# A change to a kernel

A Trainium2 kernel in raw Bass. Each change is traced through the code before it is run; then its result is given, and at the end why.

## The inputs

From the reference program:

~~~python
kernel_name = 'mk_macaron_d2_jaxref_r4_e44e8f'
~~~

The reference program's inputs, by name, type and shape:

~~~text
L0_attn_x: float32 [2, 2048, 256]
L0_attn_Wq: float32 [256, 256]
L0_attn_Wk: float32 [256, 256]
L0_attn_Wv: float32 [256, 256]
L0_attn_Wff: float32 [256, 256]
L0_attn_bff: float32 [256]
L0_ffn_gate_w: float32 [6, 256]
L0_ffn_gate_b: float32 [6]
L0_ffn_ew1: float32 [6, 256, 256]
L0_ffn_ew2: float32 [6, 256, 256]
L0_ffn_ew3: float32 [6, 256, 256]
L0_ffn_fc1: float32 [256, 256]
L0_ffn_fc2: float32 [256, 256]
L0_ffn_fc3: float32 [256, 256]
L1_attn_w_q: float32 [256, 256]
L1_attn_w_k: float32 [256, 256]
L1_attn_w_v: float32 [256, 256]
L1_attn_w_o: float32 [256, 256]
L1_attn_rel_emb: float32 [65, 16]
L1_ffn_wf: float32 [256, 256]
L1_ffn_uf: float32 [256, 256]
L1_ffn_bf: float32 [256]
L1_ffn_wi: float32 [256, 256]
L1_ffn_ui: float32 [256, 256]
L1_ffn_bi: float32 [256]
L1_ffn_wc: float32 [256, 256]
L1_ffn_uc: float32 [256, 256]
L1_ffn_bc: float32 [256]
L1_ffn_wo: float32 [256, 256]
L1_ffn_uo: float32 [256, 256]
L1_ffn_bo: float32 [256]
L1_ffn_in_c: float32 [256]
~~~

## The kernel

This version passes the check below. Parts that the changes do not touch are left out, as marked.

~~~python
from contextlib import ExitStack
import numpy as np
import concourse.bass as bass
from concourse import mybir
ALU = mybir.AluOpType
ACT = mybir.ActivationFunctionType
F32 = mybir.dt.float32
BF16 = mybir.dt.bfloat16
F32R = mybir.dt.float32r
AX_X = mybir.AxisListType.X
P = 128
D = 256
C = D // P
NB, S = 2, 2048
TOK = NB * S
TT = TOK // P
BLK = 512
TB = BLK // P
# ... lines 19 to 21 left out
H, DH = 16, 16
HC = P // DH
# ... lines 24 to 26 left out
        self.nc, self.io = nc, io
# ... lines 28 to 35 left out
        first = [n for n in nums if n - 1 not in nums]
        after = [n + 1 for n in nums if n + 1 not in nums]
# ... lines 38 to 47 left out
    def sb(name, shape, dt=F32):
        return ctx.enter_context(nc.sbuf_tensor(name, shape, dt))
    k.X = sb("X", [P, TT, D])
    k.xn = sb("xn", [P, 2, TB, D])
# ... lines 52 to 55 left out
    k.psum = ctx.enter_context(nc.psum_tensor("psum", [P, 8, BLK], F32))
# ... lines 57 to 59 left out
    def sb(name, shape):
        return ctx.enter_context(k.nc.sbuf_tensor(f"{name}{n}", shape, F32))
# ... lines 62 to 70 left out
        self.xn = sem("ln_xn")
# ... lines 72 to 113 left out
        for half in range(2):
            body(it * 2 + half, half, False)
    for half in range(2):
# ... lines 117 to 121 left out
        for half in range(2):
            body(it * 2 + half, half, False)
    for half in range(2):
# ... lines 125 to 127 left out
        for half in range(2):
            body(it * 2 + half, half, 2)
    for half in range(2):
        body(blocks - 2 + half, half, 1 - half)
def load_stage(k, ctx):
    nc, io = k.nc, k.io
# ... lines 134 to 146 left out
def moe_stage(k, ctx, run):
    nc, io = k.nc, k.io
    sem = lambda name: k.semaphore(f"moe{run}_{name}")
    with ExitStack() as local:
        def sb(name, shape, dt=F32):
            return local.enter_context(nc.sbuf_tensor(f"moe{run}_{name}", shape, dt))
        NW = 3 * C * D
# ... lines 154 to 176 left out
        s_w = sem("weights")
# ... lines 178 to 196 left out
        with nc.Block() as block:
            @block.sync
            def _(sp):
                sp.wait_ge(s_zero, 1)
                sp.dma_start(gwT[:, :, :], io["gwT"][:, :, :]).then_inc(s_w, 16)
                sp.dma_start(gb[:, :], io["gb"][:, :]).then_inc(s_w, 16)
                sp.dma_start(tie[:, :], io["tie"][:, :]).then_inc(s_w, 16)
                for e in range(E + 1):
# ... lines 205 to 212 stand in the diff
                ln.pool_rstd(pool, 0, 0)
                def blockwise(n, half, last):
# ... lines 215 to 223 left out
            def _(pe):
                def transpose(n, half, c):
                    if c == 0:
                        pe.wait_ge(ln.xn, n + 1)
# ... lines 228 to 331 left out
            def _(dve):
# ... lines 333 to 394 left out
                def split(e):
                    dve.wait_ge(w_hi, e + 1)
                    part = slice(e * NW, (e + 1) * NW)
# ... lines 398 to 400 left out
                dve.wait_ge(s_w, 16 * 3)
# ... lines 402 to 423 left out
NH = NB * H
KT = S // P
QB = S // BLK
REL = 32
BAND = REL + P
SKEW = BAND + 1
NEG = -1e18
GROUP = 4
VW = DH + 1
VP = 32
def batch(n):
    return n // (NBLK // NB)
def within(n):
    return n % (NBLK // NB)
# ... lines 438 to 444 stand in the diff
    k.RD = dram(k, "reciprocals", (NH, S))
# ... lines 446 to 461 stand in the diff
    with ExitStack() as local:
        def sb(name, shape, dt=F32):
            return local.enter_context(nc.sbuf_tensor(f"qkvc_{name}", shape, dt))
        NW = 3 * C * D
        HW = H // 2 * REL
# ... lines 467 to 471 left out
        cs = sb("rope", [P, 2, S])
# ... lines 473 to 476 left out
        hmask = sb("hmask", [P, HC])
# ... lines 478 to 482 left out
        s_w = sem("weights")
# ... lines 484 to 496 left out
        W_DMAS = 5
        with nc.Block() as block:
            @block.sync
            def _(sp):
                sp.dma_start(w_in[:, :], io["attn1_w"][:, 0:NW]).then_inc(s_w, 16)
                sp.dma_start(cs[:, :, :], io["rope"][:, :, :]).then_inc(s_w, 16)
                sp.dma_start(hmask[:, :], io["hmask"][:, :]).then_inc(s_w, 16)
                sp.dma_start(relt[:, :, :], io["relT"][:, :, :]).then_inc(s_w, 16)
                row = io["rel"][0:1, :].unsqueeze(1).to_broadcast([P, H, DH])
                sp.dma_start(rel0row[:, :, :], row).then_inc(s_w, 16)
                def store(n, u):
                    kind, e = u // 2, u % 2
                    sp.wait_ge(lo_ready, n * NU + u + 1)
                    dst = k.QC[kind][:, e, bass.ds(batch(n) * H, H), :, bass.ds(within(n) * BLK, BLK)]
                    sp.dma_start(dst.rearrange("t h p c -> (h p) t c"), parts[:, u, :, :].bitcast(F32)).then_inc(s_parts[u], 16)
                def store_rel(n, half):
                    sp.wait_ge(b_free, 2 + n * 2 + 2)
                    dst = k.TD[bass.ds(batch(n) * H, H), :, bass.ds(within(n) * TB, TB), :].rearrange("h p t j -> p h (t j)")
# ... lines 515 to 707 left out
PARTS_ROWS = 3 * DH
TILE_ROWS = 64
FULL_BANKS = 3
WIDE = 2 * BLK
# ... lines 712 to 715 left out
def qkv_full_stage(k, ctx, V):
    nc, io = k.nc, k.io
    sem = lambda name: k.semaphore(f"qkvf_{name}")
    with ExitStack() as local:
        def sb(name, shape, dt=F32):
            return local.enter_context(nc.sbuf_tensor(f"qkvf_{name}", shape, dt))
        NW = 3 * C * D
# ... lines 723 to 729 left out
        s_w = sem("weights")
# ... lines 731 to 743 left out
                def store(n, u):
                    kind, m = u // C, u % C
                    sp.wait_ge(lo_ready, CREDIT + n * NU + u + 1)
                    dst = k.QF[kind][:, bass.ds(batch(n) * D + m * P, P), bass.ds(within(n) * BLK, BLK)]
                    sp.dma_start(dst.rearrange("t p c -> p t c"), parts[:, u, :, :].bitcast(F32)).then_inc(s_parts[u], 16)
# ... lines 749 to 871 left out
def heads_full_stage(k, ctx, V):
    nc, io = k.nc, k.io
    sem = lambda name: k.semaphore(f"full_{name}")
    with ExitStack() as local:
        def sb(name, shape, dt=F32):
            return local.enter_context(nc.sbuf_tensor(f"full_{name}", shape, dt))
# ... lines 878 to 881 left out
        osb = sb("out", [P, 2, BLK])
        mx = sb("tops", [P, 2, KT, 2])
        mm = sb("top", [P, 2, KT])
        rows = sb("rows", [KT, 2, P], F32R)
# ... lines 886 to 899 left out
        pv_done = sem("pv_done")
# ... lines 901 to 906 left out
        o_free = sem("o_free")
        o_stored = [sem(f"o_stored{r}") for r in range(2)]
# ... lines 909 to 914 left out
        def segment(q, left):
            out = [(1, (q + 1) % 4, p) for p in range(AHEAD, SEG)] if left else []
            if left > 1:
                out += [(2, (q + 2) % 4, p) for p in range(AHEAD) if p != ROW_AT]
            return out
        ROW_KT = (SEG - AHEAD + ROW_AT) // 2 - 1
        with nc.Block() as block:
            @block.sync
            def _(sp):
                def load(i, q):
                    sp.wait_ge(pv_done, i * KT + KT)
                    row = bass.ds(i * DH, DH)
                    for base in (0, TILE_ROWS):
                        sp.dma_start(q_sb[base:base + 2 * DH, q, :].bitcast(F32), k.QF[0][0:2, row, :]).then_inc(qk_loaded[q], 16)
                        sp.dma_start(q_sb[base + 2 * DH:base + 3 * DH, q, :].bitcast(F32), k.QF[0][0, row, :]).then_inc(qk_loaded[q], 16)
                        sp.dma_start(k_sb[base:base + DH, q, :].bitcast(F32), k.QF[1][0, row, :]).then_inc(qk_loaded[q], 16)
                        sp.dma_start(k_sb[base + DH:base + 3 * DH, q, :].bitcast(F32), k.QF[1][0:2, row, :]).then_inc(qk_loaded[q], 16)
                def row_load(i, q):
                    sp.wait_ge(row_done, 1 + i + 1)
                    for base in (0, TILE_ROWS):
                        at = base + PARTS_ROWS
                        dst = q_sb[at:at + 1, q, :].bitcast(F32)
                        sp.dma_start(dst, rows[:, q % 2, :].bitcast(F32)).then_inc(row_loaded[q], 16)
                def store(j, r):
                    sp.wait_ge(o_free, 1 + j + 1)
                    for b in range(QB):
                        cols = slice(b * BLK, (b + 1) * BLK)
                        sp.dma_start(k.ND[bass.ds(j * DH, DH), cols], osb[32 * b:32 * b + DH, r, :]).then_inc(o_stored[r], 16)
                        sp.dma_start(k.DD[bass.ds(j, 1), cols], osb[32 * b + DH:32 * b + VW, r, :]).then_inc(o_stored[r], 16)
# ... lines 944 to 952 left out
                def body(i, q):
                    load(i + 3, (q + 3) % 4)
                    store(i - 1, (q + 1) % 2)
                    row_load(i + 1, (q + 1) % 4)
# ... lines 957 to 971 left out
                def body(i, q, left):
                    pool.wait_ge(pv_done, PVC + (i - 1) * KT)
                    src = V[:, bass.ds(i // H, 1), bass.ds(i % H, 1), :, :].rearrange("p a b t d -> p (a b t) d")
                    nc.gpsimd.tensor_copy(vh[:, q % 2, :, 0:DH], src).then_inc(vh_ready, 1)
# ... lines 976 to 1057 left out
                def exps(i, q, kt, units):
                    if units[0] == 0:
                        act.wait_ge(pv_done, PVC + i * KT + kt - 3)
                    for n in units:
                        u = kt * NQ + n
                        act.wait_ge(s_ready, i * NS + u + 1)
                        nc.scalar.activation(pT[:, kt % 4, n * BLK:(n + 1) * BLK], k.psum[:, bank(q, u), :],
                                             ACT.Exp).then_inc(p_ready, 1)
# ... lines 1066 to 1068 left out
                def out(i, r):
                    act.wait_ge(pv_done, PVC + (i + 1) * KT)
                    act.wait_ge(o_stored[r], 16 * (1 + 2 * QB * (i // 2)))
                    nc.scalar.copy(osb[:, r, :], k.psum[:, 7, :]).then_inc(o_free, 1)
                row(0, 0)
                exps(0, 0, 0, (0, 1, 2))
                def body(i, q, left):
                    exps(i, q, 0, (3,))
                    for kt in range(1, KT):
                        exps(i, q, kt, range(NQ))
                        if left and kt == ROW_KT + 1:
                            act.wait_ge(row_loaded[(q + 3) % 4], 32 * ((i + 3) // 4 + (q + 3) % 4 // 3))
                            row(i + 1, (q + 1) % 4)
                    if left:
                        exps(i + 1, (q + 1) % 4, 0, (0, 1, 2))
                    out(i, q % 2)
                full_heads_loop(act, body)
            @block.vector
            def _(dve):
# ... lines 1088 to 1113 left out
                def body(i, q, left):
                    for ahead, h, p in segment(q, left):
                        if p == 1 and ahead == 2:
                            top(i + 1, (q + 1) % 4)
                        far(i + ahead, h, p)
                    if left == 1:
                        top(i + 1, (q + 1) % 4)
                full_heads_loop(dve, body)
NSTEP = KT // 2
# ... lines 1123 to 1131 left out
def step_maxima(n):
    small, large = n, KT - 1 - n
    far = lambda t: max(t * P - REL, 0)
    first = min(far(large), WIDE)
# ... lines 1136 to 1138 left out
    at, second = 0, []
    for t, lo, hi, entry in rest:
        second.append((t, lo, hi, at, entry))
        at = BLK if hi - lo <= BLK else hi - lo
# ... lines 1143 to 1151 left out
def heads_causal_stage(k, ctx, V):
    nc, io = k.nc, k.io
    sem = lambda name: k.semaphore(f"causal_{name}")
    with ExitStack() as local:
        def sb(name, shape, dt=F32):
            return local.enter_context(nc.sbuf_tensor(f"causal_{name}", shape, dt))
        q_sb = sb("q", [P, 4, S], F32R)
        k_sb = sb("k", [P, 4, S], F32R)
# ... lines 1160 to 1174 stand in the diff
        SEG = NF + 1
        LOADS = 8
        PVC = 4 * NSTEP
        PC = NS
        UNITS = [step_units(n) for n in range(NSTEP)]
        MAXIMA = [u for n in range(NSTEP) for u in step_maxima(n)]
# ... lines 1181 to 1186 stand in the diff
        const = sem("const")
        s_ready = sem("s_ready")
        p_ready = sem("p_ready")
        pv_done = sem("pv_done")
# ... lines 1191 to 1193 left out
        mm_ready = sem("mm_ready")
        row_ready = sem("row_ready")
# ... lines 1196 to 1202 stand in the diff
            return 4 + (q + u) % FULL_BANKS
        def slot(q, p):
            return 2 * ((q * SEG + p) % 2)
        def far_of(p):
            return p if p < ROW_AT else p - 1
# ... lines 1208 to 1218 stand in the diff
                out += [(2, (q + 2) % 4, p) for p in range(LEAD) if p != ROW_AT]
            return out
        SIDE = (0, 1, 1, 0, 1)
        ROW_STEP = (SEG - LEAD + ROW_AT + 2) // 3 - 1
# ... lines 1223 to 1234 stand in the diff
                        sp.dma_start(q_sb[base:base + 2 * DH, q, :].bitcast(F32), head_rows(slice(0, 2), 0)).then_inc(qk_loaded[q], 16)
# ... lines 1236 to 1247 stand in the diff
                        at = base + PARTS_ROWS
                        dst = q_sb[at:at + 1, q, :].bitcast(F32)
# ... lines 1250 to 1292 stand in the diff
                for q in (2, 3):
                    nc.gpsimd.memset(k_sb[:, q, :].bitcast(F32), 1.0).then_inc(ones, 1)
                pool.wait_ge(const, 1)
                def gather(i, q):
                    pool.wait_ge(pv_done, PVC + (i - 1) * NSTEP)
                    src = V[:, bass.ds(i // H, 1), bass.ds(i % H, 1), :, :].rearrange("p a b t d -> p (a b t) d")
                    nc.gpsimd.tensor_copy(vh[:, q % 2, :, 0:DH], src).then_inc(vh_ready, 1)
                def store_band(i, n):
# ... lines 1301 to 1319 stand in the diff
            @block.tensor
            def _(pe):
                def score(i, q, n, x):
# ... lines 1323 to 1333 left out
                    at = slice(base, base + PARTS_ROWS + 1)
# ... lines 1335 to 1339 left out
                def bias(q, n, x):
                    kt, lo, hi = UNITS[n][x]
                    b = bank(q, n * NU + x)
                    for t, diagonal in unit_bias(UNITS[n][x]):
                        at = (t - lo) * P
# ... lines 1345 to 1352 left out
                def weighted(i, q, n):
                    pe.wait_ge(p_ready, PC + i * NS + (n + 1) * NU)
                    if n == 0:
                        pe.wait_ge(vh_ready, i + 1)
                        pe.wait_ge(o_free, i + 1)
                    for kt in (n, KT - 1 - n):
                        for j in range(QB):
                            tiles = range(kt + (j - kt) % QB, KT, QB)
                            if not tiles:
                                continue
                            first = place(n, tiles[0], kt)
# ... lines 1364 to 1414 left out
                def body(i, q, left):
                    ring = segment(q, left)
                    for n in range(NSTEP):
# ... lines 1418 to 1421 left out
                        more = n + 1 < NSTEP or left
# ... lines 1423 to 1440 left out
            def _(act):
                act.sem_inc(p_ready, PC)
                act.sem_inc(o_free, 1)
                act.sem_inc(row_done, 1)
                def exps(i, q, n, units):
                    if units[0] == 0:
                        act.wait_ge(pv_done, PVC + i * NSTEP + n - 1)
                    for x in units:
                        u = n * NU + x
                        kt, lo, hi = UNITS[n][x]
                        first = place(n, lo, kt)
                        act.wait_ge(s_ready, i * NS + u + 1)
                        dst = pT[:, n % 2, first:first + hi - lo, :].rearrange("p t c -> p (t c)")
                        nc.scalar.activation(dst, k.psum[:, bank(q, u), 0:(hi - lo) * P], ACT.Exp).then_inc(p_ready, 1)
# ... lines 1455 to 1477 stand in the diff
                dve.sem_inc(pv_done, PVC)
                dve.sem_inc(m_free, 2)
                for q in (0, 1):
# ... lines 1481 to 1489 stand in the diff
                    kind, pieces = MAXIMA[u]
                    dve.wait_ge(m_ready, i * NF + u + 1)
# ... lines 1492 to 1494 left out
                            last = nc.vector.reduce_max(mx[:, r, t, entry:entry + 1], both[:, off:off + hi - lo], AX_X)
                    else:
# ... lines 1497 to 1505 stand in the diff
                                                                  bt[:, q, t, c0:BAND], 1.0, -3e38, ALU.add, ALU.max,
                                                                  mx[:, r, t, 2:3])
                    last.then_inc(m_free, 1)
                def tops(i, q, first=False):
# ... lines 1510 to 1513 left out
                    if not first:
                        dve.wait_ge(row_done, i)
                    dve.wait_ge(mm_stored[r], 16 * (i // 2 + 1))
                    nc.vector.tensor_copy(mm[:, r, :], top[:, r, :]).then_inc(mm_ready, 1)
                dve.wait_ge(const, 3)
                for p in range(SEG):
                    if p != ROW_AT:
                        far(0, 0, p, True)
                for p in range(LEAD):
                    if p == 1:
                        tops(0, 0, True)
                    if p != ROW_AT:
                        far(1, 1, p)
                def body(i, q, left):
                    for ahead, h, p in segment(q, left):
                        if p == 1 and ahead == 2:
                            tops(i + 1, (q + 1) % 4)
                        far(i + ahead, h, p)
                    if left == 1:
                        tops(i + 1, (q + 1) % 4)
                full_heads_loop(dve, body)
def alloc_big(k, ctx):
    n = k.scratch = k.scratch + 1
    k.big = ctx.enter_context(k.nc.sbuf_tensor(f"big{n}", [P, 19 * 1024], F32))
def full_attention(k, ctx):
    alloc_full_attention(k, ctx)
    with ExitStack() as local:
        V = local.enter_context(k.nc.sbuf_tensor("full_values", [P, NB, H, KT, DH], F32))
# ... lines 1542 to 1548 left out
def project_full_stage(k, ctx):
    nc, io = k.nc, k.io
    sem = lambda name: k.semaphore(f"proj0_{name}")
    big = k.big
    at = [0]
    def take(n):
        at[0] += n
        return big[:, at[0] - n:at[0]]
    w = take(C * D).rearrange("p (c f) -> p c f", c=C)
    num = take(2 * C * BLK).rearrange("p (r c n) -> p r c n", r=2, c=C)
    rd = take(2 * C * BLK).rearrange("p (r c n) -> p r c n", r=2, c=C)
# ... lines 1560 to 1580 stand in the diff
            sp.dma_start(k.RD.rearrange("i (b c) -> (i b) c", b=QB), rec).then_inc(s_rec, 16)
            sp.wait_ge(s_rec, 32)
            def load(n, half):
                sp.wait_ge(o_ready, (n + 1) * C)
                cols = bass.ds(within(n) * BLK, BLK)
# ... lines 1586 to 1592 stand in the diff
        @block.tensor
        def _(pe):
# ... lines 1595 to 1605 stand in the diff
                    for t2 in range(2):
                        t = 2 * pair + t2
                        for c in range(C):
                            last_mm = nc.tensor.matmul(k.psum[:, 4 + pair, t2 * D:(t2 + 1) * D],
# ... lines 1610 to 1614 left out
        def _(dve):
            dve.sem_inc(o_ready, 2 * C)
            dve.sem_inc(y_free, 2)
            dve.wait_ge(s_rec, 16)
# ... lines 1619 to 1630 stand in the diff
                                            ALU.add).then_inc(s_b, 1)
                    dve.wait_ge(s_b, n * 2 + pair + 1)
                    dve.wait_ge(y_ready, 4 + n * 2 + pair + 1)
                    nc.vector.tensor_tensor(tiles, k.psum[:, 4 + pair, :].rearrange("p (t n) -> p t n", t=2), tiles,
                                            ALU.add).then_inc(y_free, 1)
            looped(dve, NBLK, blockwise)
def project_causal_stage(k, ctx):
    nc, io = k.nc, k.io
    sem = lambda name: k.semaphore(f"proj1_{name}")
    with ExitStack() as local:
        def sb(name, shape, dt=F32):
            return local.enter_context(nc.sbuf_tensor(f"proj1_{name}", shape, dt))
        w = sb("w", [P, C, D])
        num = sb("num", [P, 2, C, BLK])
        rd = sb("recip", [P, 2, C, BLK])
        o = sb("o", [P, 2, C, BLK])
        sm = sb("sum", [P, C, BLK])
        rec = sb("rec", [P, BLK])
# ... lines 1649 to 1653 left out
        jmask = sb("jmask", [P, GROUP])
        dbig = sb("dbig", [P, GROUP, DH])
        s_w, s_rec, s_rc = sem("weights"), sem("recip_dma"), sem("recip")
        s_top = sem("tops")
        s_ld = [sem(f"loaded{r}") for r in range(2)]
# ... lines 1659 to 1664 left out
        o_ready = sem("o_ready")
        y_ready, y_free = sem("y_ready"), sem("y_free")
        W_DMAS = 3 + GROUP
# ... lines 1668 to 1674 stand in the diff
                def band(n, half):
                    sp.wait_ge(tp_ready, (n + 1) * TB)
                    for t in range(TB):
                        tile = bass.DynSlice(batch(n) * H * KT + within(n) * TB + t, H, KT)
                        src = k.PB[tile, 1:1 + P * SKEW].rearrange("h (r c) -> r h c", c=SKEW)[:, :, 0:REL]
                        sp.dma_start(wt[:, half, t, :].rearrange("p (h j) -> p h j", h=H), src).then_inc(s_wt[half], 16)
# ... lines 1681 to 1689 stand in the diff
                wv = io["attn1_w"].rearrange("p (k x) -> p k x", x=C * D)
                sp.dma_start(w[:, :, :].rearrange("p c f -> p (c f)"), wv[:, 3, :]).then_inc(s_w, 16)
                for g in range(GROUP):
                    sp.dma_start(rel[g * REL:(g + 1) * REL, :], io["rel"][1:1 + REL, :]).then_inc(s_w, 16)
                sp.dma_start(rel0[:, :], io["rel"][0:1, :].to_broadcast([P, DH])).then_inc(s_w, 16)
                sp.dma_start(jmask[:, :], io["jmask"][:, :]).then_inc(s_w, 16)
                sp.wait_ge(s_rc, 1)
                sp.dma_start(k.RD.rearrange("i (b c) -> (i b) c", b=QB), rec[:, :]).then_inc(s_rec, 16)
                sp.wait_ge(s_rec, 32)
                load(0, 0)
                band(1, 1)
                load(1, 1)
# ... lines 1702 to 1706 left out
            def _(pe):
                pe.sem_inc(tp_ready, 2 * TB)
                pe.wait_ge(s_w, 16 * W_DMAS)
# ... lines 1710 to 1726 left out
                def out(n, half):
                    pe.wait_ge(o_ready, 2 * C + (n + 1) * C)
                    for pair in range(2):
                        pe.wait_ge(y_free, n * 2 + pair + 1)
                        for t2 in range(2):
                            t = 2 * pair + t2
                            for c in range(C):
                                last = nc.tensor.matmul(k.psum[:, 4 + pair, t2 * D:(t2 + 1) * D],
                                                        o[:, half, c, t * P:(t + 1) * P], w[:, c, :],
                                                        start=(c == 0), stop=(c == C - 1))
                        last.then_inc(y_ready, 1)
# ... lines 1738 to 1749 left out
            def _(act):
# ... lines 1751 to 1754 left out
                def copy(n, t):
                    act.wait_ge(tp_ready, 2 * TB + n * TB + t + 1)
                    if t == 0:
                        act.wait_ge(ex_ready, 2 * C + (n - 1) * C)
                    nc.scalar.copy(wT[:, :, t * P:(t + 1) * P],
                                   k.psum[:, 6 + t % 2, :].rearrange("p (g n) -> p g n", n=P)).then_inc(tp_free, 1)
# ... lines 1761 to 1766 left out
                def blockwise(n, half, left):
                    for t in range(TB):
                        if left > 0:
                            copy(n + 1, t)
# ... lines 1771 to 1774 left out
            def _(dve):
                dve.sem_inc(o_ready, 2 * C)
                dve.sem_inc(y_free, 2)
                def lower(n, half):
                    dve.wait_ge(s_wt[half], 16 * TB * (n // 2 + 1))
                    for t in range(TB):
                        scores = wt[:, half, t, :].rearrange("p (h j) -> p h j", h=H)
# ... lines 1782 to 1788 stand in the diff
                    dve.wait_ge(y_ready, n * 2 + 2)
                    for c in range(C):
                        dve.wait_ge(sum_done, C + n * C + c + 1)
                        nc.vector.tensor_tensor(o[:, half, c, :], sm[:, c, :], rd[:, half, c, :], ALU.mult).then_inc(o_ready, 1)
                def update(n):
                    for pair in range(2):
                        tiles = k.X[:, bass.ds(n * TB + 2 * pair, 2), :]
                        dve.wait_ge(y_ready, 4 + n * 2 + pair + 1)
                        nc.vector.tensor_tensor(tiles, k.psum[:, 4 + pair, :].rearrange("p (t n) -> p t n", t=2), tiles,
# ... lines 1798 to 1801 left out
                dve.wait_ge(s_rec, 16)
                nc.vector.reciprocal(rec[:, :], rec[:, :]).then_inc(s_rc, 1)
                dve.wait_ge(s_w, 16 * W_DMAS)
                nc.vector.tensor_tensor(rel[:, :], rel[:, :], rel0[:, :], ALU.subtract).then_inc(s_rel, 1)
                dve.wait_ge(s_rel, 1)
                nc.vector.tensor_tensor(dbig[:, :, :], rel[:, :].unsqueeze(1).to_broadcast([P, GROUP, DH]),
                                        jmask[:, :].unsqueeze(2).to_broadcast([P, GROUP, DH]), ALU.mult).then_inc(s_rel, 1)
# ... lines 1809 to 1817 left out
def lstm_stage(k, ctx, run):
    nc, io = k.nc, k.io
    sem = lambda name: k.semaphore(f"lstm{run}_{name}")
    big = k.big
    at = [0]
    def take(n):
        at[0] += n
        return big[:, at[0] - n:at[0]]
# ... lines 1826 to 1841 left out
    s_w, s_b0 = sem("weights"), sem("b0")
# ... lines 1843 to 1847 left out
    o_ready = sem("o_ready")
# ... lines 1849 to 2003 left out
    nc, io = k.nc, k.io
# ... lines 2005 to 2025 left out
def causal_attention(k, ctx):
    with ExitStack() as local:
        V = local.enter_context(k.nc.sbuf_tensor("causal_values", [P, NB, H, KT, DH], F32))
# ... lines 2029 to 2033 left out
def lstm(run):
    def stage(k, ctx):
        with ExitStack() as local:
            alloc_scratch(k, local)
            lstm_stage(k, ctx, run)
    return stage
STAGES = [moe(0), full_attention, moe(1), lstm(0), causal_attention, lstm(1)]
def _tables():
    f = np.float32
    inv = (f(1.0) / f(10000.0) ** (np.arange(0, DH, 2, dtype=f) / f(DH))).astype(f)
    ang = np.outer(np.arange(S, dtype=f), inv).astype(f)
    cos, sin = np.cos(ang).astype(f), np.sin(ang).astype(f)
# ... lines 2046 to 2056 stand in the diff
    return np.ascontiguousarray(w.reshape(n, C, P, o).transpose(2, 0, 1, 3).reshape(P, n * C * o))
def kernel(**inputs):
# ... lines 2059 to 2086 left out
    maps, io = {}, {}
# ... lines 2088 to 2090 left out
        io[name] = nc.dram_tensor(f"in_{name}", v.shape, _mybir.dt.from_np(v.dtype), kind="ExternalInput").ap()
# ... lines 2092 to 2095 left out
~~~

## The check

Each version is built for the chip and then run in the instruction-level simulator with its race detector on. The run must end, and the outputs must be finite and agree with the reference within bounds. A version can fail by a data race, a semaphore race, a deadlock, NaN or inf, wrong values, a read of memory that it has not written, or a refusal by the build. The simulator fills memory that was never written with NaN and refuses most reads of bytes that still belong to an earlier tile. The race detector takes semaphore waits and drains, with what follows from them, as order. Queue order serves between TensorE's matmuls and transposes, except in the row-tile case below; on another engine it does not order a compute instruction's write after an earlier compute instruction's read, whatever the distance. It also counts as data races, when nothing orders them, two engines on one PSUM bank and 32-partition quadrant, reads included; two matmuls from different row tiles of one tiling mode into one bank and quadrant; and two Pool instructions in which different Q7 cores both read or both write the same 16 partitions, the cores being counted from each operand's start partition. A wait on an engine's compute instruction covers its earlier compute instructions. Most reads of SBUF or PSUM bytes last written under another tensor's name are refused, padding included.

## Change 1, to the kernel above

~~~diff
--- before.py
+++ after.py
@@ -205,8 +205,6 @@
                     if e >= 2:
                         sp.wait_ge(w_lo, e - 1)
                     sp.dma_start(w_in[:, e % 2, :], io["moe_w"][:, e * NW:(e + 1) * NW]).then_inc(s_in[e % 2], 16)
-                if run == 1:
-                    fill_bias_tiles(k, sp)
             @block.gpsimd
             def _(pool):
                 nc.gpsimd.memset(pT[:, :, :], 0.0).then_inc(s_zero, 1)
@@ -438,7 +436,8 @@
 def dram(k, name, shape, dt=F32):
     return k.nc.dram_tensor(name, shape, dt, kind="Internal").ap()
 HALF = DH // 2
-FILLS = 4
+BIAS_ROW = KT * BAND + 1
+PAIRS = 4
 def alloc_attention(k, ctx):
     k.ND = dram(k, "out_heads", (NH * DH, S))
     k.DD = dram(k, "denominators", (NH, S))
@@ -446,16 +445,9 @@
     k.QC = [dram(k, f"rot_parts{m}", (2, 2, NH, HALF, S)) for m in range(2)]
     k.MD = dram(k, "row_tops", (NH, P, KT))
     k.TD = dram(k, "rel_scores", (NH, P, KT, REL))
-    k.BB = dram(k, "bias_tiles", (NH * KT * P * SKEW + SKEW,))
+    k.BB = dram(k, "bias_tiles", (NH * P * BIAS_ROW + 1,))
+    k.OD = dram(k, "causal_heads", (NH, VW, S))
     k.PB = dram(k, "band_scores", (NH * KT, P * SKEW + 4))
-    k.filled = k.nc.alloc_semaphore(name="bias_filled")
-def fill_bias_tiles(k, sp):
-    n = NH // FILLS
-    for i in range(FILLS):
-        tiles = k.BB[0:NH * KT * P * SKEW].rearrange("(t x) -> t x", x=P * SKEW)
-        dst = tiles[i * n * KT:(i + 1) * n * KT, 0:P * BAND]
-        src = k.io["bias0"][0:1, :].to_broadcast([n * KT, P * BAND])
-        sp.dma_start(dst, src).then_inc(k.filled, 16)
 def qkv_causal_stage(k, ctx, V):
     nc, io = k.nc, k.io
     sem = lambda name: k.semaphore(f"qkvc_{name}")
@@ -1160,15 +1152,19 @@
         bt = sb("bias", [P, 4, KT, BAND])
         pT = sb("probs", [P, 2, KT + 1, P])
         vh = sb("vh", [P, 2, KT, VP])
-        osb = sb("out", [P, 2, BLK])
+        osb = sb("out", [P, BLK])
         mx = sb("tops", [P, 2, KT, 3])
         top = sb("top", [P, 2, KT])
         turn = sb("turn", [P, 2, NSTEP])
         mm = sb("top_short", [P, 2, KT], F32R)
         rows = sb("rows", [KT, 2, P], F32R)
         negI = sb("negident", [P, P])
-        tail = sb("band_tail", [P, 4, BAND])
-        head = k.xn[:, :, :, :].rearrange("p a b c -> p (a b c)")[:, 0:(KT - 4) * BAND].rearrange("p (t c) -> p t c", c=BAND)
+        HALF_ROW = KT // 2 * BAND
+        skew_rows = sb("skew_rows", [P, HALF_ROW + 1])
+        spare = k.xn[:, :, :, :].rearrange("p a b c -> p (a b c)")
+        bands = spare[:, 0:2 * PAIRS * BAND].rearrange("p (t c) -> p t c", c=BAND)
+        compact = spare[:, 2 * PAIRS * BAND:2 * PAIRS * BAND + KT * REL].rearrange("p (t j) -> p t j", j=REL)
+        mask = spare[:, 2 * PAIRS * BAND + KT * REL:(2 * PAIRS + 1) * BAND + KT * REL]
         NU = 5
         NS = NSTEP * NU
         NF = 3 * NSTEP
@@ -1181,6 +1177,10 @@
         assert all(len(u) == NU for u in UNITS)
         qk_loaded = [sem(f"qk_loaded{q}") for q in range(4)]
         bt_loaded = [sem(f"bt_loaded{q}") for q in range(4)]
+        mask_loaded = sem("mask_loaded")
+        mask_set = sem("mask_set")
+        rel_loaded = sem("rel_loaded")
+        spread_done = sem("spread_done")
         skewed = sem("skewed")
         row_loaded = [sem(f"row_loaded{q}") for q in range(4)]
         ones = sem("ones")
@@ -1196,7 +1196,7 @@
         row_done = sem("row_done")
         vh_ready = sem("vh_ready")
         o_free = sem("o_free")
-        o_stored = [sem(f"o_stored{r}") for r in range(2)]
+        o_stored = sem("o_stored")
         mm_stored = [sem(f"mm_stored{r}") for r in range(2)]
         band_stored = [sem(f"band_stored{n}") for n in range(NSTEP)]
         def bank(q, u):
@@ -1208,11 +1208,9 @@
         def place(n, t, kt):
             return t + 1 if kt == n else t - kt
         def band_tile(n, i):
-            o = 2 * n + i
-            return head[:, o, :] if o < KT - 4 else tail[:, o - (KT - 4), :]
+            return bands[:, 2 * (n % PAIRS) + i, :]
         def band_pair(n):
-            o = 2 * n
-            return head[:, o:o + 2, :] if o < KT - 4 else tail[:, o - (KT - 4):o - (KT - 4) + 2, :]
+            return bands[:, 2 * (n % PAIRS):2 * (n % PAIRS) + 2, :]
         def segment(q, left):
             out = [(1, (q + 1) % 4, p) for p in range(LEAD, SEG)] if left else []
             if left > 1:
@@ -1223,12 +1221,21 @@
         with nc.Block() as block:
             @block.sync
             def _(sp):
-                def skew(i):
-                    rows = k.BB[1:1 + NH * KT * P * SKEW].rearrange("(h t p c) -> h t p c", h=NH, t=KT, p=P)
-                    dst = rows[bass.ds(i, 1), :, :, 0:REL].rearrange("a t p j -> p (a t) j")
-                    src = k.TD[bass.ds(i, 1), :, :, :].rearrange("a p t j -> p (a t) j")
-                    sp.dma_start(dst, src).then_inc(skewed, 16)
-                def load(i, q, ahead=True):
+                def load_rel(i):
+                    if not isinstance(i, int) or i > 0:
+                        sp.wait_ge(spread_done, 2 * i)
+                    sp.dma_start(compact[:, :, :], k.TD[bass.ds(i, 1), :, :, :].rearrange("a p t j -> p (a t) j")).then_inc(rel_loaded, 16)
+                def skew(i, part):
+                    sp.wait_ge(spread_done, 2 * i + part + 1)
+                    lines = k.BB[1:1 + NH * P * BIAS_ROW].rearrange("(h p x) -> h p x", h=NH, p=P)
+                    dst = lines[bass.ds(i, 1), :, part * HALF_ROW:(part + 1) * HALF_ROW + part].rearrange("a p x -> (a p) x")
+                    sp.dma_start(dst, skew_rows[:, 0:HALF_ROW + part]).then_inc(skewed, 16)
+                def load_bias(i, q):
+                    sp.wait_ge(skewed, 32 * (i + 1))
+                    heads = k.BB[0:NH * P * BIAS_ROW].rearrange("(h x) -> h x", h=NH)
+                    src = heads[bass.ds(i, 1), 0:P * KT * BAND].rearrange("a (r t c) -> (a r) t c", r=P, c=BAND)
+                    sp.dma_start(bt[:, q, :, :], src).then_inc(bt_loaded[q], 16)
+                def load(i, q):
                     sp.wait_ge(pv_done, i * NSTEP + NSTEP)
                     head_rows = lambda part, x: k.QC[x][part, :, bass.ds(i, 1), :, :]
                     for base in (0, TILE_ROWS):
@@ -1236,12 +1243,6 @@
                         sp.dma_start(q_sb[base + 2 * DH:base + 3 * DH, q, :].bitcast(F32), head_rows(0, 0)).then_inc(qk_loaded[q], 16)
                         sp.dma_start(k_sb[base:base + DH, q, :].bitcast(F32), head_rows(0, 1)).then_inc(qk_loaded[q], 16)
                         sp.dma_start(k_sb[base + DH:base + 3 * DH, q, :].bitcast(F32), head_rows(slice(0, 2), 1)).then_inc(qk_loaded[q], 16)
-                    sp.wait_ge(skewed, 16 * (i + 1))
-                    tiles = k.BB[0:NH * KT * P * SKEW].rearrange("(t x) -> t x", x=P * SKEW)
-                    src = tiles[bass.ds(i * KT, KT), 0:P * BAND]
-                    sp.dma_start(bt[:, q, :, :], src.rearrange("t (r c) -> r t c", c=BAND)).then_inc(bt_loaded[q], 16)
-                    if ahead:
-                        skew(i + 1)
                 def row_load(i, q):
                     sp.wait_ge(row_done, 1 + i + 1)
                     for base in (0, TILE_ROWS):
@@ -1250,43 +1251,65 @@
                         sp.dma_start(dst, rows[:, q % 2, :].bitcast(F32)).then_inc(row_loaded[q], 16)
                     sp.dma_start(k.MD[bass.ds(i, 1), :, :].rearrange("a p t -> (a p) t"),
                                  mm[:, q % 2, :].bitcast(F32)).then_inc(mm_stored[q % 2], 16)
-                def store(j, r):
+                def store(j):
                     sp.wait_ge(o_free, 1 + j + 1)
                     for b in range(QB):
-                        cols = lambda x: x.rearrange("r (b j n) -> r b j n", j=QB, n=P)[:, :, b, :]
-                        blocks = lambda x: x.rearrange("r (b n) -> r b n", n=P)
-                        sp.dma_start(cols(k.ND[bass.ds(j * DH, DH), :]), blocks(osb[32 * b:32 * b + DH, r, :])).then_inc(o_stored[r], 16)
-                        sp.dma_start(cols(k.DD[bass.ds(j, 1), :]), blocks(osb[32 * b + DH:32 * b + VW, r, :])).then_inc(o_stored[r], 16)
+                        dst = k.OD[bass.ds(j, 1), :, :].rearrange("a r (m b n) -> (a r) m b n", b=QB, n=P)[:, :, b, :]
+                        src = osb[32 * b:32 * b + VW, :].rearrange("r (m n) -> r m n", n=P)
+                        sp.dma_start(dst, src).then_inc(o_stored, 16)
+                sp.sem_inc(o_stored, 16 * QB)
                 for r in range(2):
-                    sp.sem_inc(o_stored[r], 16)
                     sp.sem_inc(mm_stored[r], 16)
                 sp.sem_inc(row_loaded[3], 32)
-                sp.wait_ge(k.filled, 16 * FILLS)
-                skew(0)
+                sp.dma_start(mask, io["bias0"][:, :]).then_inc(mask_loaded, 16)
+                load_rel(0)
                 sp.wait_ge(ones, 4)
-                for q in range(3):
-                    load(q, q)
+                load(0, 0)
+                skew(0, 0)
+                skew(0, 1)
+                load_rel(1)
+                load(1, 1)
+                load_bias(0, 0)
+                skew(1, 0)
+                skew(1, 1)
+                load_rel(2)
+                load(2, 2)
+                load_bias(1, 1)
+                skew(2, 0)
+                skew(2, 1)
+                load_rel(3)
+                load_bias(2, 2)
                 row_load(0, 0)
                 load(3, 3)
+                skew(3, 0)
+                skew(3, 1)
+                load_rel(4)
+                load_bias(3, 3)
+                skew(4, 0)
+                skew(4, 1)
+                load_rel(5)
                 row_load(1, 1)
-                def body(i, q):
-                    load(i + 3, (q + 3) % 4)
-                    store(i - 1, (q + 1) % 2)
-                    row_load(i + 1, (q + 1) % 4)
+                def body(i, q, left):
+                    if left > 2:
+                        load(i + 3, (q + 3) % 4)
+                        load_bias(i + 3, (q + 3) % 4)
+                    if left > 3:
+                        skew(i + 4, 0)
+                    store(i - 1)
+                    if left > 3:
+                        skew(i + 4, 1)
+                    if left > 4:
+                        load_rel(i + 5)
+                    if left:
+                        row_load(i + 1, (q + 1) % 4)
                 with sp.Fori(0, NH // 4 - 2) as it:
                     for q in (1, 2, 3, 4):
-                        body(it * 4 + q, q % 4)
-                for i in range(NH - 7, NH - 3):
-                    load(i + 3, (i + 3) % 4, i + 4 < NH)
-                    store(i - 1, (i - 1) % 2)
-                    row_load(i + 1, (i + 1) % 4)
-                for i in range(NH - 3, NH):
-                    store(i - 1, (i - 1) % 2)
-                    if i + 1 < NH:
-                        row_load(i + 1, (i + 1) % 4)
-                store(NH - 1, (NH - 1) % 2)
+                        body(it * 4 + q, q % 4, 5)
+                for i in range(NH - 7, NH):
+                    body(i, i % 4, NH - 1 - i)
+                store(NH - 1)
+                sp.wait_ge(o_stored, 16 * QB * (NH + 1))
                 for r in range(2):
-                    sp.wait_ge(o_stored[r], 16 * (1 + 2 * QB * NH // 2))
                     sp.wait_ge(mm_stored[r], 16 * (1 + NH // 2))
             @block.gpsimd
             def _(pool):
@@ -1301,19 +1324,38 @@
                     pool.wait_ge(m_free, 2 + i * NF + 3 * n + 3)
                     dst = k.PB[bass.DynSlice(i * KT + n, 2, KT - 1 - 2 * n), 0:P * BAND].rearrange("t (r c) -> r t c", c=BAND)
                     pool.dma_start(dst, band_pair(n)).then_inc(band_stored[n], 16)
+                def spread(i, part):
+                    if part == 0:
+                        pool.wait_ge(rel_loaded, 16 * (i + 1))
+                    if not isinstance(i, int) or i + part > 0:
+                        pool.wait_ge(skewed, 16 * (2 * i + part))
+                    wide = skew_rows[:, 0:HALF_ROW].rearrange("p (t c) -> p t c", c=BAND)
+                    tiles = slice(part * KT // 2, (part + 1) * KT // 2)
+                    nc.gpsimd.tensor_copy(wide[:, :, 0:REL], compact[:, tiles, :]).then_inc(spread_done, 1)
+                pool.wait_ge(mask_set, 1)
+                for i in range(3):
+                    spread(i, 0)
+                    spread(i, 1)
                 gather(0, 0)
                 for p in range(SEG):
                     if p != ROW_AT and far_of(p) % 3 == 2:
                         store_band(0, far_of(p) // 3)
+                spread(3, 0)
+                spread(3, 1)
                 for p in range(LEAD):
                     if p != ROW_AT and far_of(p) % 3 == 2:
                         store_band(1, far_of(p) // 3)
                 def body(i, q, left):
+                    more = not isinstance(i, int) or i + 4 < NH
                     if left:
                         gather(i + 1, (q + 1) % 4)
-                    for ahead, h, p in segment(q, left):
+                    if more:
+                        spread(i + 4, 0)
+                    for at, (ahead, h, p) in enumerate(segment(q, left)):
                         if far_of(p) % 3 == 2:
                             store_band(i + ahead, far_of(p) // 3)
+                        if at == 2 and more:
+                            spread(i + 4, 1)
                 full_heads_loop(pool, body)
                 for n in range(NSTEP):
                     pool.wait_ge(band_stored[n], 16 * NH)
@@ -1455,23 +1497,23 @@
                 def row(i, q):
                     act.wait_ge(row_ready, i + 1)
                     nc.scalar.copy(rows[:, q % 2, :], k.psum[0:KT, slot((q + 1) % 4, ROW_AT), 0:P]).then_inc(row_done, 1)
-                def out(i, r):
+                def out(i):
                     act.wait_ge(pv_done, PVC + (i + 1) * NSTEP)
-                    act.wait_ge(o_stored[r], 16 * (1 + 2 * QB * (i // 2)))
-                    nc.scalar.copy(osb[:, r, :], k.psum[:, 7, :]).then_inc(o_free, 1)
+                    act.wait_ge(o_stored, 16 * QB * (i + 1))
+                    nc.scalar.copy(osb[:, :], k.psum[:, 7, :]).then_inc(o_free, 1)
                 row(0, 0)
                 exps(0, 0, 0, (0, 1, 2))
                 def body(i, q, left):
                     for n in range(NSTEP):
-                        exps(i, q, n, (3, 4))
                         if left and n == ROW_STEP + 1:
                             act.wait_ge(row_loaded[(q + 3) % 4], 32 * ((i + 3) // 4 + (q + 3) % 4 // 3))
                             row(i + 1, (q + 1) % 4)
+                        exps(i, q, n, (3, 4))
                         if n + 1 < NSTEP:
                             exps(i, q, n + 1, (0, 1, 2))
                     if left:
                         exps(i + 1, (q + 1) % 4, 0, (0, 1, 2))
-                    out(i, q % 2)
+                    out(i)
                 full_heads_loop(act, body)
             @block.vector
             def _(dve):
@@ -1481,9 +1523,12 @@
                     nc.vector.memset(k_sb[:, q, :].bitcast(F32), 1.0).then_inc(ones, 1)
                 nc.vector.memset(vh[:, :, :, DH + 1:VP], 0.0)
                 nc.vector.memset(vh[:, :, :, DH:DH + 1], 1.0).then_inc(const, 1)
-                nc.vector.memset(band_tile(0, 0)[:, 0:REL], NEG)
                 nc.vector.memset(mx[:, :, :, :], -3e38)
+                nc.vector.memset(skew_rows[:, HALF_ROW:HALF_ROW + 1], 0.0)
                 nc.vector.tensor_scalar(negI[:, :], k.ident[:, :], -1.0, None, ALU.mult).then_inc(const, 2)
+                dve.wait_ge(mask_loaded, 16)
+                wide = skew_rows[:, 0:HALF_ROW].rearrange("p (t c) -> p t c", c=BAND)
+                nc.vector.tensor_copy(wide, mask.unsqueeze(1).to_broadcast([P, KT // 2, BAND])).then_inc(mask_set, 1)
                 def far(i, q, p, first=False):
                     u = far_of(p)
                     r, b = q % 2, slot(q, p)
@@ -1497,9 +1542,14 @@
                         n = u // 3
                         if n == 0:
                             dve.wait_ge(bt_loaded[q], 16 * (i // 4 + 1))
-                        if not first:
-                            dve.wait_ge(band_stored[n], 16 * i)
-                        nc.vector.memset(turn[:, r, n:n + 1], 0.0)
+                        if n >= PAIRS:
+                            dve.wait_ge(band_stored[n - PAIRS], 16 * (i + 1))
+                        elif not first:
+                            dve.wait_ge(band_stored[n + PAIRS], 16 * i)
+                        if n == 0:
+                            nc.vector.memset(band_tile(0, 0)[:, 0:REL], NEG)
+                        else:
+                            nc.vector.memset(turn[:, r, n:n + 1], 0.0)
                         for side, t in enumerate(pieces):
                             c0 = 0 if t else REL
                             last = nc.vector.tensor_tensor_reduce(band_tile(n, side)[:, c0:BAND], k.psum[:, b + side, c0:BAND],
@@ -1560,21 +1610,19 @@
     o = take(2 * C * BLK).rearrange("p (r c n) -> p r c n", r=2, c=C)
     rec = take(BLK)
     bias = take(D)
-    spread = take(P)
     s_w, s_rec, s_rc = sem("weights"), sem("recip_dma"), sem("recip")
     s_ld = [sem(f"loaded{r}") for r in range(2)]
-    rb_ready = sem("rb_ready")
     o_ready = sem("o_ready")
     y_ready = sem("y_ready")
     y_free = sem("y_free")
     s_b = sem("bias_added")
-    W_DMAS = 3
+    W_DMAS = 2
+    LD = 16 * (1 + C)
     with nc.Block() as block:
         @block.sync
         def _(sp):
             wv = io["attn0_w"].rearrange("p (k x) -> p k x", x=C * D)
             sp.dma_start(big[:, 0:C * D], wv[:, 3, :]).then_inc(s_w, 16)
-            sp.dma_start(spread[0:HC, :], io["spread"][:, :]).then_inc(s_w, 16)
             sp.dma_start(bias, io["bff"][0:1, :].to_broadcast([P, D])).then_inc(s_w, 16)
             sp.dma_start(rec, k.DD.rearrange("i (b c) -> (i b) c", b=QB)).then_inc(s_rec, 16)
             sp.wait_ge(s_rc, 1)
@@ -1586,7 +1634,9 @@
                 src = k.ND[bass.ds(batch(n) * D, D), cols]
                 sp.dma_start(num[:, half, :, :], src.rearrange("(c p) n -> p c n", p=P)).then_inc(s_ld[half], 16)
                 src = k.RD[bass.ds(batch(n) * H, H), cols]
-                sp.dma_start(rd[0:HC, half, :, :], src.rearrange("(c h) n -> h c n", h=HC)).then_inc(s_ld[half], 16)
+                for c in range(C):
+                    every = src[c * HC:(c + 1) * HC, :].unsqueeze(1).to_broadcast([HC, DH, BLK])
+                    sp.dma_start(rd[:, half, c, :], every).then_inc(s_ld[half], 16)
             with sp.Fori(0, NBLK // 2) as it:
                 for half in range(2):
                     load(it * 2 + half, half)
@@ -1595,11 +1645,6 @@
             pe.sem_inc(y_ready, 4)
             pe.wait_ge(s_w, 16 * W_DMAS)
             def blockwise(n, half, last):
-                pe.wait_ge(s_ld[half], 32 * (n // 2 + 1))
-                for c in range(C):
-                    pe.wait_ge(o_ready, 2 * C + (n - 1) * C + c + 1)
-                    nc.tensor.matmul(k.psum[:, c, :], spread[0:HC, :], rd[0:HC, half, c, :],
-                                     start=True, stop=True).then_inc(rb_ready, 1)
                 pe.wait_ge(o_ready, 2 * C + (n + 1) * C)
                 for pair in range(2):
                     pe.wait_ge(y_free, n * 2 + pair + 1)
@@ -1619,12 +1664,11 @@
             nc.vector.reciprocal(rec, rec).then_inc(s_rc, 1)
             dve.wait_ge(s_w, 16 * W_DMAS)
             def blockwise(n, half, last):
-                dve.wait_ge(s_ld[half], 32 * (n // 2 + 1))
+                dve.wait_ge(s_ld[half], LD * (n // 2 + 1))
                 for c in range(C):
-                    dve.wait_ge(rb_ready, n * C + c + 1)
                     if c == 0:
                         dve.wait_ge(y_ready, 4 + (n - 1) * 2)
-                    nc.vector.tensor_tensor(o[:, half, c, :], k.psum[:, c, :], num[:, half, c, :], ALU.mult).then_inc(o_ready, 1)
+                    nc.vector.tensor_tensor(o[:, half, c, :], rd[:, half, c, :], num[:, half, c, :], ALU.mult).then_inc(o_ready, 1)
                 for pair in range(2):
                     tiles = k.X[:, bass.ds(n * TB + 2 * pair, 2), :]
                     nc.vector.tensor_tensor(tiles, tiles, bias.unsqueeze(1).to_broadcast([P, 2, D]),
@@ -1668,7 +1712,7 @@
         with nc.Block() as block:
             @block.sync
             def _(sp):
-                sp.dma_start(rec[:, :], k.DD.rearrange("i (b c) -> (i b) c", b=QB)).then_inc(s_rec, 16)
+                sp.dma_start(rec[:, :], k.OD[:, DH, :].rearrange("i (b c) -> i b c", b=QB)).then_inc(s_rec, 16)
                 for b in range(NB):
                     src = k.MD[b * H:(b + 1) * H, :, :].rearrange("h p t -> p h t")
                     sp.dma_start(tops[:, b * H:(b + 1) * H, :], src).then_inc(s_top, 16)
@@ -1681,9 +1725,9 @@
                 def load(n, half):
                     sp.wait_ge(o_ready, (n + 1) * C)
                     cols = bass.ds(within(n) * BLK, BLK)
-                    src = k.ND[bass.ds(batch(n) * D, D), cols]
-                    sp.dma_start(num[:, half, :, :], src.rearrange("(c p) n -> p c n", p=P)).then_inc(s_ld[half], 16)
                     for c in range(C):
+                        src = k.OD[bass.ds(batch(n) * H + c * HC, HC), 0:DH, cols]
+                        sp.dma_start(num[:, half, c, :], src).then_inc(s_ld[half], 16)
                         src = k.RD[bass.ds(batch(n) * H + c * HC, HC), cols].unsqueeze(1).to_broadcast([HC, DH, BLK])
                         sp.dma_start(rd[:, half, c, :], src).then_inc(s_ld[half], 16)
                 band(0, 0)
@@ -1782,7 +1826,7 @@
                         top = tops[:, bass.ds(batch(n) * H, H), bass.ds(within(n) * TB + t, 1)].to_broadcast([P, H, REL])
                         nc.vector.tensor_tensor(scores, scores, top, ALU.subtract).then_inc(lower_done, 1)
                 def combine(n, half):
-                    dve.wait_ge(s_ld[half], 48 * (n // 2 + 1))
+                    dve.wait_ge(s_ld[half], 64 * (n // 2 + 1))
                     for c in range(C):
                         dve.wait_ge(ex_ready, 2 * C + n * C + c + 1)
                         nc.vector.tensor_tensor(sm[:, c, :], k.psum[:, 2 + c, :], num[:, half, c, :], ALU.add).then_inc(sum_done, 1)
@@ -2046,11 +2090,10 @@
     pair = np.arange(P) % HALF
     rope = np.stack([cos.T[pair], sin.T[pair]], axis=1).astype(f)
     r, c = np.arange(P)[:, None], np.arange(BAND)[None, :]
-    mask = np.where(c - REL > r, f(NEG), f(0)).astype(f).reshape(1, P * BAND)
+    mask = np.where((c >= REL) & (c < BAND - 1 - r), f(NEG), f(0)).astype(f)
     hm = (np.arange(P)[:, None] // HALF % HC == np.arange(HC)[None, :]).astype(f)
-    spread = np.ascontiguousarray((np.arange(P)[None, :] // DH == np.arange(HC)[:, None]).astype(f))
     jm = (np.arange(P)[:, None] // REL == np.arange(GROUP)[None, :]).astype(f)
-    return {"rope": rope, "bias0": mask, "hmask": hm, "jmask": jm, "spread": spread}
+    return {"rope": rope, "bias0": mask, "hmask": hm, "jmask": jm}
 def _feature_major(ws):
     w = np.stack([np.asarray(x).T for x in ws])
     n, i, o = w.shape
~~~

### Trace

1. Diff inventory, in order.
 - moe: `fill_bias_tiles` call dropped.
 - DRAM: `BB` reshaped to `NH * P * BIAS_ROW + 1`; `OD` new; `k.filled` and the fill function gone.
 - causal SBUF: `osb` is one slot, `tail` is gone, `skew_rows` is new; `bands`, `compact` and `mask` lie in `k.xn`.
 - Semaphores: `mask_loaded`, `mask_set`, `rel_loaded`, `spread_done` are new, and `o_stored` becomes single.
 - `band_tile`/`band_pair` use `n % PAIRS`.
 - sync: `load_rel`, `skew` in two parts, `load_bias`, a new store and a new order.
 - Pool: `spread`. ACT: `out`, and `row` moved earlier. DVE: mask copy, band waits, NEG memset.
 - project_full: the broadcast goes by DMA instead of matmul. project_causal: reads `OD`, 64 per load.
 - tables: `mask` is [P, BAND], `spread` removed.

2. Sizes. KT=16, BAND=160, so BIAS_ROW=2561 and HALF_ROW=1280. In `spare` (2048 floats) bands take 0:1280, compact 1280:1792, mask 1792:1952, so they fit and are disjoint.

3. SBUF total in bytes. q, k, X and V are 4×32768=131072; bt 40960, pT 17408, vh 4096, xn 8192, skew_rows 5124, osb 2048, rows 1024, negI 512, mx 384, top/turn/mm 320. The sum is 211140. An fp32 identity adds 512, giving 211652 against about 208 KiB (the usable figure of the Trainium skill's SBUF page). The change adds 5124−2048−2560=516. The other common tensors are in left-out lines, so a small risk stays open.

4. Is the skew arithmetic right? A write puts line p, column x at `1 + p*2561 + x`; a read takes row r at `r*2560 + y`, y=160t+c. For y≥r+1, x=y−r−1.
 - c≥r+1: c'=c−r−1. c'<32 is the relative score; c'≥32 gives NEG where c'<159−r, that is c≥r+33. This matches the old `c - REL > r`.
 - c≤r, t≥1: c'=159−r+c in tile t−1, at least 32 and at least 159−r, so 0.
 - c≤r, t=0, r≥1: line r−1 at x=2560−r+c. Its mask is 0 from 160−r, and x=2560 is the memset column.
 Values hold for every r≥1.

5. What remains is r=0, t=0, c=0. The read address inside head h is h·128·2561. For h≥1 that is the last element of head h−1's line 127, written by `skew(h-1, 1)`. For h=0 it is `BB[0]`. Who writes it? `lines = k.BB[1:1 + ...]` starts at 1, and the only other writer, `fill_bias_tiles`, is deleted. `heads = k.BB[0:...]` with `0:P * KT * BAND` includes it. So `load_bias(0, 0)` reads four never-written bytes into `bt[0, 0, 0, 0]`. Before the change, the fill covered offset 0.

6. Is that NaN consumed? DVE uses `c0 = 0 if t else REL`, so t=0 starts at column 32. The PE `bias` operand is in left-out lines; key columns before 0 would have no use at t=0. Wrong values are not indicated, but the DMA itself reads the unwritten element.

7. Prologue order. sync: `load_rel(0)`, `load(0,0)`, then `skew(0,0)` waits spread_done 1. Pool passes `mask_set` 1 (DVE waits `mask_loaded` first) and rel_loaded 16. `spread(0,1)` needs skewed 16, then `load_rel(1)` needs spread_done 2. Heads 1 and 2 follow likewise up to skewed 96. `row_load(0,0)` waits row_done 2: far(0) needs bt 0 (issued) and Pool's bands, which come before `spread(3,0)`. `skew(3,0)` then waits 7, and that spread needs rel_loaded 64 and skewed 96, both available. No cycle.

8. Middle trip, i=10. `load_bias(13)` waits skewed 448, supplied by trip 9. `skew(14,0)` waits spread_done 29 and needs `load_rel(14)` of trip 9. `skew(14,1)` waits 30, after three ring entries that need only head 11 bands and row_loaded for head 10. Last trips: sync stops `load_rel` at 31 (i=26) and skew at 31 (i=27), while Pool stops by `i + 4 < NH` once i is an integer. The loop helper's split is left out; it must leave heads 28 up to integer trips.

9. Skew buffer hazards. `spread` waits `skewed, 16 * (2 * i + part)`, so only one skew DMA is in flight and the count cannot be met early. `compact` is reloaded after `spread_done, 2 * i`. Pool reading and writing SBUF from partition 0 is legal.

10. Band slots. n=4, head 0 waits band_stored[0]≥16; n=0, head 1 waits band_stored[4]≥16. Slot 0's first 32 columns get NEG again at each n==0. bt slots: `load(i+3)` waits pv_done 8(i+4), which with PVC=32 means head i−1 has finished.

11. Output. `out(i)` waits 64(i+1) = initial 64 + 64i from earlier stores, and the end wait is 64·33. The store has shapes [17,4,128] on both sides. `OD` is fully written, so `rec` and `num` read written data; four DMAs per half give 64.

12. ACT `row` moved. `ROW_STEP` counts ring items before the row, so PE reaches it without the later exps(3,4); `exps(n, 0..2)` were issued a step earlier. `rows` reuse is still behind `row_loaded`.

13. project_full. Three DMAs give LD=48. rd now fills all partitions. The o_ready wait at n=2 is 6 = 4+2, after block 0's reads. o reuse is behind y_ready 4+2(n−1). Both SBUF inputs start at partition 0, so in the same quadrant, which the Trainium skill's VectorE page asks for.

14. Weighing. Synchronisation and mask values close. The printed lines leave one element, `BB[0]`, read at the first bias load on every schedule with no writer anywhere. It appears unused afterwards, so a checker lenient on DMA copies would let the version through; by the stated rule it is a read of unwritten memory. Space is a lesser risk. The forecast is a refusal for that read, with real doubt.

Verdict before the run: it reads memory that it has not written, or goes out of bounds (chance of passing: 45 in 100).

### Result

The version produced NaN or inf.

~~~text
NonfiniteError: bias_tiles has 1 nan elements, 0.00030517578125%
~~~

## Trying a fix

Step 5 found it: `bias_tiles` is `k.BB`, and one NaN at 0.00030517578125% is 1 of 327680 = 128·2560, the source of `load_bias(0, 0)`. `BB[0]` needs a finite write, completed before that load; only head 0 lacks a predecessor, so one prologue write suffices.

~~~diff
--- before.py
+++ after.py
@@ -1263,4 +1263,5 @@
                 sp.sem_inc(row_loaded[3], 32)
                 sp.dma_start(mask, io["bias0"][:, :]).then_inc(mask_loaded, 16)
+                sp.dma_start(k.BB[0:1].rearrange("(a x) -> a x", a=1), io["bias0"][0:1, 0:1]).then_inc(mask_loaded, 16)
                 load_rel(0)
                 sp.wait_ge(ones, 4)
@@ -1270,4 +1271,5 @@
                 load_rel(1)
                 load(1, 1)
+                sp.wait_ge(mask_loaded, 32)
                 load_bias(0, 0)
                 skew(1, 0)
@@ -1527,5 +1529,5 @@
                 nc.vector.memset(skew_rows[:, HALF_ROW:HALF_ROW + 1], 0.0)
                 nc.vector.tensor_scalar(negI[:, :], k.ident[:, :], -1.0, None, ALU.mult).then_inc(const, 2)
-                dve.wait_ge(mask_loaded, 16)
+                dve.wait_ge(mask_loaded, 32)
                 wide = skew_rows[:, 0:HALF_ROW].rearrange("p (t c) -> p t c", c=BAND)
                 nc.vector.tensor_copy(wide, mask.unsqueeze(1).to_broadcast([P, KT // 2, BAND])).then_inc(mask_set, 1)
~~~

The mask's first entry is 0, since column 0 lies below `REL`, so `BB[0]` becomes finite. Both waiters now ask for 32, the full total of the two DMAs, so neither can pass early, and neither DMA depends on a later step. `skew` starts at element 1, so no write overlaps. The remaining risk is a second fault behind this one, such as the moved ACT `row` against left-out PE lines, or a shape refusal of the one-element copy. Chance of passing: 77 in 100.

The patched version passed the check.

The pass confirms that a finite `BB[0]`, completed before `load_bias(0, 0)`, is enough for the check, though the patched version was not run on a chip. The patch cures the fault and keeps the whole change. It adds one order that DVE's data does not need: the mask copy now waits for the one-element copy as well. The count of 32 itself is needed while both DMAs increment `mask_loaded`, because nothing orders the increments of the one after those of the other, and a wait for 16 could be met in part by the wrong DMA.

## Why change 1 failed

The deciding rule is the check's: memory that was never written holds NaN, and a version fails by NaN or inf. The message names the internal buffer `bias_tiles`, not an output. Before the change, `fill_bias_tiles` wrote through `k.BB[0:...]`, which covered offset 0, so the later shifted writes could start at 1.

On a chip the element would hold leftover bytes in `bt[0, 0, 0, 0]`. DVE skips it with `c0 = 0 if t else REL`, but the TensorE `bias` operand is left out. Harm is unlikely but not settled.

The trace in hindsight. The cause was right; the kind of failure was not. Step 14 expected "a refusal for that read", while the run reported NaN.

Step 5 decided it: `lines` starts at 1, `heads` at 0, and the fill is gone. The address identities of step 4, on which it builds, hold too.

The first run already settles the space doubt of step 3, since the failing version was built and reached the simulator. Step 12 and the loop helper's split in step 8 rested on left-out lines; the patched version's pass bears both out as far as the check goes. Step 6 also rested on such lines, for the TensorE use of column 0, and that doubt stays open, because the patched version gives the element a finite value.

To carry over. When a full fill of a DRAM buffer is replaced by shifted writes, check that every offset read is written before the read, the first and last offsets above all. Check the first head separately, because later heads may be covered by their neighbour's last element.
